# A change to a kernel

A Trainium2 kernel in raw Bass. Each change is traced through the code before it is run; then its result is given, and at the end why.

## The inputs

The reference program's inputs, by name, type and shape:

~~~text
x: float32 [4, 256, 256]
ctx_768: float32 [4, 4096, 192]
mask_BxS2_bf1: bool [4, 4096]
mask_BxS_bf1: bool [4, 256]
L0_xattn_Wq: float32 [256, 256]
L0_xattn_Wk: float32 [192, 256]
L0_xattn_Wv: float32 [192, 256]
L0_xattn_Wo: float32 [256, 256]
L0_attn_Wq: float32 [256, 512]
L0_attn_Wk: float32 [256, 512]
L0_attn_Wv: float32 [256, 512]
L0_attn_Wo: float32 [512, 256]
L0_ffn_gate_W: float32 [8, 256]
L0_ffn_gate_b: float32 [8]
L0_ffn_wi_W: float32 [1024, 256]
L0_ffn_wi_b: float32 [1024]
L0_ffn_wo_W: float32 [256, 1024]
L0_ffn_wo_b: float32 [256]
L0_ffn_lora_A: float32 [8, 4, 256]
L0_ffn_lora_B: float32 [8, 1024, 4]
L1_xattn_Wq: float32 [256, 128]
L1_xattn_Wk: float32 [192, 128]
L1_xattn_Wv: float32 [192, 256]
L1_xattn_W_film_in: float32 [256, 512]
L1_xattn_b_film_in: float32 [512]
L1_xattn_W_film_out: float32 [256, 512]
L1_xattn_b_film_out: float32 [512]
L1_xattn_g_norm_in: float32 [256]
L1_xattn_b_norm_in: float32 [256]
L1_xattn_g_norm_out: float32 [256]
L1_xattn_b_norm_out: float32 [256]
L1_xattn_g_ffn: float32 [256]
L1_xattn_b_ffn: float32 [256]
L1_xattn_W1: float32 [256, 1024]
L1_xattn_b1: float32 [1024]
L1_xattn_W2: float32 [1024, 256]
L1_xattn_b2: float32 [256]
L1_xattn_log_dt: float32 [256]
L1_xattn_A_re: float32 [256, 64]
L1_xattn_A_im: float32 [256, 64]
L1_xattn_C_re: float32 [256, 64]
L1_xattn_C_im: float32 [256, 64]
L1_xattn_D_skip: float32 [256]
L1_xattn_mod_gate: float32 []
L1_attn_Wq: float32 [256, 256]
L1_attn_bq: float32 [256]
L1_attn_Wk: float32 [256, 256]
L1_attn_bk: float32 [256]
L1_attn_Wv: float32 [256, 256]
L1_attn_bv: float32 [256]
L1_attn_Wp: float32 [256, 256]
L1_attn_bp: float32 [256]
L1_ffn_weight: float32 [256, 256]
L1_ffn_bias: float32 [256]
L1_ffn_delta_w: float32 [256, 8]
L1_ffn_delta_act: float32 [1]
~~~

## The kernel

This version passes the check below. Parts that the changes do not touch are left out, as marked.

~~~python
from contextlib import ExitStack, nullcontext
import numpy as np
import concourse.bass as bass
from concourse import mybir
F32 = mybir.dt.float32
BF16 = mybir.dt.bfloat16
I32 = mybir.dt.int32
U8 = mybir.dt.uint8
ALU = mybir.AluOpType
ACT = mybir.ActivationFunctionType
AX = mybir.AxisListType
NB, T, D, NK, CD = 4, 256, 256, 4096, 192
# ... lines 13 to 26 left out
    def up(self, key=None):
        self.n += self.step
        if key is not None:
            assert not self.counted or self.values[key] == self.n, key
            self.values[key] = self.n
        return self.sem, self.step
    def at(self, key):
        return self.sem, self.values[key] if self.counted else 1
# ... lines 35 to 45 left out
    def take(self, key, *until, hold=False):
        n = len(self.aps)
        i = next(k % n for k in range(self.i + 1, self.i + 1 + n) if not self.held[k % n])
        free, self.until[i], self.held[i] = self.until[i], until, hold
        self.i = i
        self.where[key] = i
        return self.aps[i], free
# ... lines 53 to 55 left out
    def at(self, key):
        return self.aps[self.where[key]]
# ... lines 58 to 68 left out
    at = [0] * n
# ... lines 70 to 80 left out
def acopy(e, o, i):
    return e.activation(o, i, ACT.Copy)
# ... lines 83 to 85 left out
def build(nc, dr, spec, out):
    ctx = ExitStack()
    with ctx:
# ... lines 89 to 118 left out
        R = [ctx.enter_context(nc.psum_tensor(f"R{i}", [128, 1024], F32)) for i in range(3)]
        B2 = [ctx.enter_context(nc.psum_tensor(f"B{i}", [128, 512], F32)) for i in range(2)]
# ... lines 121 to 157 left out
        def two(ap, a=2):
            return ap.rearrange("p (a t) -> p a t", a=a)
        def row2(v, n=256):
            return v.rearrange("p (o n) -> p o n", o=1).broadcast_to([128, 2, n])
        def load(e, name, t, S):
            e.dma_start(t[:, :], dr["pk_" + name]).then_inc(*S.up(name))
        def stage_x0(c):
# ... lines 165 to 175 left out
            XN = sbt(c, "XN", [128, 2, 256])
# ... lines 177 to 196 left out
            ring, side = Slots(R[0:2]), Slots([R[2][:, 0:512], R[2][:, 512:1024], B2[0], B2[1]])
# ... lines 198 to 269 left out
            def tensor(e):
                def job(kind, b, *at):
# ... lines 272 to 354 left out
                    elif kind == "max":
                        g, buf, qs = at[0], at[0] % 2, QS[b % 2]
                        base, done = 33 * (4 * b + g), 34 * (4 * b + g)
                        taken = [ring.take(("max", b, g, j)) for j in range(2)]
# ... lines 359 to 393 left out
                        for j, (_, free) in enumerate(taken):
                            ring.release(("max", b, g, j), *free)
                for j in begin():
                    job(*j)
                def scores(p, kt):
                    b, g = divmod(p, 4)
                    buf = g % 2
                    ps, free = ring.take(("s", p, kt), (EX, (p, kt)))
# ... lines 402 to 455 left out
            def scalar(e):
                def job(kind, b, *at):
# ... lines 458 to 461 left out
                    elif kind == "k":
                        tl, ch = at
                        e.wait_ge(*KP.at((b, tl, ch)))
                        for i in range(2):
# ... lines 466 to 468 left out
                            acopy(e, RT[m % 3][:, :], side.at(("k", b, tl, ch, i))[:, :]).then_inc(*KC.up((b, tl, ch, i)))
# ... lines 470 to 477 left out
                def sums(p):
# ... lines 479 to 481 left out
                    acopy(e, AS[:, :], side.at(("acc", p))[:, 0:256]).then_inc(*ASC.up(divmod(p, 4)))
                for p, kt in pairs:
                    for k0 in (kt, kt + 1):
# ... lines 485 to 487 left out
                        e.activation(P[(32 * p + k0) % 3][:, :], ring.at(("s", p, k0))[:, :], ACT.Exp).then_inc(*EX.up((p, k0)))
# ... lines 489 to 493 left out
            def vector(e):
                def job(kind, b, *at):
# ... lines 496 to 537 left out
                    elif kind == "q" and at[0] == 1:
                        e.wait_ge(*QP.at(("tr", b)))
                        e.tensor_copy(XT[:, :, :], two(side.at(("qt", b))[:, :])).then_inc(*QC.up(("xt", b)))
                    elif kind == "q" and at[0] == 2:
                        e.wait_ge(*QP.at(("q", b)))
                        e.tensor_scalar(QR[:, :, :], two(side.at(("q", b))[:, :]), 0.25, None, ALU.mult).then_inc(*QC.up(("sc", b)))
# ... lines 544 to 577 left out
                    elif kind == "max":
                        g = at[0]
                        base = 33 * (4 * b + g)
                        rs = [ring.at(("max", b, g, j)) for j in range(2)]
# ... lines 582 to 618 left out
                    elif kind == "out":
                        xb = xrows(b)
                        e.wait_ge(*OP.at(b))
                        e.tensor_tensor(xb, two(side.at(("out", b))[:, :]), xb, ALU.add).then_inc(*XU.up(b))
# ... lines 623 to 700 left out
            def sync(e):
# ... lines 702 to 737 left out
                xr = dr["x"].rearrange("(a p) d -> p a d", p=128)
                e.dma_start(X[:, 0:2, :], xr[:, 0:2, :]).then_inc(*LX0.up("x0"))
# ... lines 740 to 752 left out
                e.dma_start(X[:, 2:8, :], xr[:, 2:8, :]).then_inc(*LX.up("x"))
# ... lines 754 to 759 left out
            return dict(tensor=tensor, vector=vector, scalar=scalar, gpsimd=gpsimd, sync=sync, slots=(ring, side))
        def stage_hla(c):
            w = pack(c, "hla", OV)[1]
            nb = {}
            for i in range(2):
                for nm, sh in (("XN", [128, 2, 256]), ("XT", [128, 2, 256]), ("QT", [128, 4, 256]), ("KT", [128, 4, 256]),
# ... lines 766 to 768 left out
                    nb[nm, i] = sbt(c, f"{nm}{i}", sh)
            ring, bank = Slots(R), Slots(B2)
# ... lines 771 to 778 left out
            def tensor(e):
                def causal(nm, b, i, lhs, rhs):
                    o = []
                    for g in range(2):
                        ps, free = ring.take((nm, b, i, g), (V, (nm, b, i, g)))
# ... lines 784 to 801 left out
                for b, s in order:
                    XN, XT, QT, KT, KN, VN, A, Mq, Bm, WT, UT, UN, OT = (nb[nm, b % 2] for nm in (
# ... lines 804 to 806 left out
                    if step == "f" or step == "a" and i > 0:
# ... lines 808 to 812 left out
                        e.wait_ge(*S.at(("un", b, h)))
# ... lines 814 to 823 left out
                    elif step in ("q", "k"):
                        ps, free = ring.take((step, b), ((S, V)[step == "k"], (step + "t", b)))
# ... lines 826 to 833 left out
                    elif step in ("kn", "vn"):
                        ps, free = ring.take((step, b), (S, (step, b)))
# ... lines 836 to 866 left out
                    elif step == "e":
                        ps, free = bank.take(("ut", b, i), (S, ("un", b, i)))
# ... lines 869 to 883 left out
            def scalar(e):
                for b, s in order:
                    XT, QT, WT, KN, VN, UT, UN, OT = (nb[nm, b % 2] for nm in ("XT", "QT", "WT", "KN", "VN", "UT", "UN", "OT"))
                    step, i = place(s)
                    if step == "f" or step == "a" and i > 0:
                        h = i if step == "f" else i - 1
                        e.wait_ge(*M.at(("o", b, h)))
                        acopy(e, OT[:, h, :], bank.at(("o", b, h))[:, 0:256]).then_inc(*S.up(("o", b, h)))
                    if step == "xt":
# ... lines 893 to 895 left out
                        acopy(e, XT[:, :, :], two(bank.at(("xt", b))[:, :])).then_inc(*S.up(("xt", b)))
                    elif step == "q":
                        e.wait_ge(*M.at(("q", b)))
                        acopy(e, QT[:, :, :], two(ring.at(("q", b))[:, :], 4)).then_inc(*S.up(("qt", b)))
                    elif step in ("kn", "vn"):
                        e.wait_ge(*M.at((step, b)))
                        acopy(e, (KN if step == "kn" else VN)[:, :, :], two(ring.at((step, b))[:, :])).then_inc(*S.up((step, b)))
                    elif step == "c":
                        e.wait_ge(*M.at(("w", b, i)))
                        acopy(e, WT[:, :], bank.at(("w", b, i))[:, 0:256]).then_inc(*S.up(("w", b, i)))
                    elif step == "d":
                        e.wait_ge(*M.at(("u", b, i)))
                        e.activation(UT[:, :], bank.at(("u", b, i))[:, 0:256], ACT.Copy, scale=-1.0).then_inc(*S.up(("u", b, i)))
                    elif step == "e":
                        e.wait_ge(*M.at(("ut", b, i)))
                        acopy(e, UN[:, :, :], two(bank.at(("ut", b, i))[:, 0:256])).then_inc(*S.up(("un", b, i)))
            def vector(e):
                def causal(nm, b, i, mask, dst):
                    for g in range(2):
                        src = two(ring.at((nm, b, i, g))[:, :])[:, :, 0:384]
                        e.wait_ge(*M.at((nm, b, i, g)))
                        e.tensor_tensor(dst[:, 2 * g:2 * g + 2, :], src, row2(mask, 384), ALU.mult).then_inc(*V.up((nm, b, i, g)))
                e.wait_ge(*LH.at("hla"))
                for b, s in order:
                    XN, KT, A, Mq, Bm = (nb[nm, b % 2] for nm in ("XN", "KT", "A", "Mq", "Bm"))
# ... lines 921 to 925 left out
                    elif step == "k":
                        e.wait_ge(*M.at(("k", b)))
                        e.tensor_copy(KT[:, :, :], two(ring.at(("k", b))[:, :], 4)).then_inc(*V.up(("kt", b)))
# ... lines 929 to 936 left out
                    elif step == "add":
                        e.wait_ge(*M.at(("out", b)))
                        e.tensor_tensor(xrows(b), two(bank.at(("out", b))[:, :]), xrows(b), ALU.add).then_inc(*V.up(("x", b)))
# ... lines 940 to 946 left out
            return dict(tensor=tensor, vector=vector, scalar=scalar, gpsimd=gpsimd, sync=sync, slots=(ring, bank))
        def key_projection(c, w, bank):
# ... lines 949 to 966 left out
            def scalar(e, b, ch):
                e.wait_ge(*KM1.at(16 * b + 2 * ch + 1))
                acopy(e, K1[:, ch * 512:ch * 512 + 512], bank.at(("k", b, ch))[:, :]).then_inc(*KC1.up((b, ch)))
            return dict(tensor=tensor, scalar=scalar, sync=sync)
        def stage_moe(c, x1a):
            t_moe, w = pack(c, "moe")
            XN = [sbt(c, f"XN{i}", [128, 2, 256]) for i in range(2)]
# ... lines 974 to 978 left out
            IT = [sbt(c, f"IT{i}", [128, 8, 256]) for i in range(2)]
            ring, bank = Slots(R), Slots(B2)
# ... lines 981 to 1022 left out
            def tensor(e):
                for kind, *at in plan:
# ... lines 1025 to 1028 left out
                    elif kind == "s4d" and at[0] == "chunk" and at[2] == 3:
                        ch = at[1]
                        ps, free = ring.take(("s4", ch), (V4, ("kb", ch)))
# ... lines 1032 to 1037 left out
                    elif kind == "moe":
# ... lines 1039 to 1065 left out
                        elif s in (4, 5):
                            f2 = s - 4
                            ps, free = ring.take(("in", b, f2), (S, ("in", b, f2, 3)))
# ... lines 1069 to 1089 left out
            def scalar(e):
                for kind, *at in plan:
                    if kind == "keys":
                        keys["scalar"](e, *at)
                    elif kind == "s4d" and at[0] == "setup":
                        if at[1] == 0:
# ... lines 1096 to 1102 left out
                            e.activation(z["co"], z["t0"], ACT.Sin, bias=ws["hpi"], scale=-1.0).then_inc(*S4.up("co"))
                    elif kind == "s4d" and at[0] == "chunk":
                        ch, part = at[1:]
                        bf = flats(ch)
                        if part == 1:
# ... lines 1108 to 1110 left out
                            e.activation(bf["co"], bf["r"], ACT.Sin).then_inc(*S4.up(("sin", ch)))
                            e.wait_ge(*G4.at(("x2", ch)))
                            e.activation(bf["e"], bf["x2"], ACT.Exp).then_inc(*S4.up(("exp", ch)))
                        elif part == 2:
                            e.wait_ge(*V4.at(("si", ch)))
                            e.activation(bf["si"], bf["r"], ACT.Sin).then_inc(*S4.up(("si", ch)))
                            e.wait_ge(*V4.at(("co", ch)))
                            e.activation(bf["co"], bf["t"], ACT.Sin, bias=ws["hpi"], scale=-1.0).then_inc(*S4.up(("co", ch)))
                            e.wait_ge(*G4.at(("u2", ch)))
                            e.activation(bf["e"], bf["x2"], ACT.Exp).then_inc(*S4.up(("ue", ch)))
                    elif kind == "moe":
                        b, s = at
                        i = b % 2
                        if s == 1:
# ... lines 1125 to 1127 left out
                            acopy(e, XT[i][:, :, :], two(bank.at(("xt", b))[:, :])).then_inc(*S.up(("xt", b)))
                        elif s in (4, 5):
                            f2 = s - 4
                            ps = ring.at(("in", b, f2))
                            for f in range(4):
# ... lines 1133 to 1135 left out
                                ins = e.activation(IT[i][:, ff, :], ps[:, f * 256:f * 256 + 256], ACT.Relu, bias=w["wib"][:, ff:ff + 1])
                            ins.then_inc(*S.up(("in", b, f2, 3)))
            def vector(e):
# ... lines 1139 to 1159 left out
                for kind, *at in plan:
# ... lines 1161 to 1201 left out
                    elif kind == "s4d" and at[0] == "chunk":
                        ch, part = at[1:]
                        BF, bf = BFs[ch % 2], flats(ch)
                        if part == 1:
# ... lines 1206 to 1208 left out
                            reduced(bf["x"], bf["t"], bf["r"], ws["q4"], ws["qpi"], ("x", ch))
                        elif part == 2:
                            e.wait_ge(*S4.at(("exp", ch)))
                            e.tensor_tensor(bf["V"], bf["co"], bf["e"], ALU.mult).then_inc(*V4.up(("V", ch)))
                            e.wait_ge(*G4.at(("u", ch)))
                            e.wait_ge(*V4.now())
                            reduced(bf["x"], bf["t"], bf["r"], 0.0, 0.0, ("si", ch))
                            cosine(bf["t"], bf["r"], ("co", ch))
                        elif part == 3:
# ... lines 1218 to 1221 left out
                            e.tensor_tensor(bf["r"], bf["co"], bf["si"], ALU.add).then_inc(*V4.up())
                            e.wait_ge(*V4.now())
                            e.wait_ge(*S4.at(("ue", ch)))
                            e.tensor_tensor(bf["r"], bf["r"], bf["e"], ALU.mult).then_inc(*V4.up(("r", ch)))
                        elif part == 4:
                            e.wait_ge(*M4.at(ch))
                            e.tensor_copy(Kb[:, :, ch * 64:ch * 64 + 64], ring.at(("s4", ch))[0:16, :].rearrange("a (d b) -> a b d", b=16)).then_inc(*V4.up(("kb", ch)))
                    elif kind == "moe":
# ... lines 1230 to 1236 left out
                        elif s == 2:
# ... lines 1238 to 1240 left out
                            e.tensor_tensor(lg[:, :, :], bank.at(("gate", b))[:, 0:80].rearrange("p (a n) -> p a n", a=2), row2(w["gb"], 40), ALU.add).then_inc(*V.up(("lg", b)))
# ... lines 1242 to 1247 left out
                            e.tensor_tensor(oh, oh, row2(w["pri"], 8), ALU.mult).then_inc(*V.up())
# ... lines 1249 to 1262 left out
                        elif s == 7:
                            e.wait_ge(*M.at(("out", b)))
                            e.tensor_tensor(xb, two(bank.at(("out", b))[:, :]), xb, ALU.add).then_inc(*V.up(("add", b)))
                            e.wait_ge(*V.now())
                            e.tensor_tensor(xb, xb, row2(w["wob"]), ALU.add).then_inc(*V.up(("x", b)))
# ... lines 1268 to 1300 left out
            return dict(tensor=tensor, vector=vector, scalar=scalar, gpsimd=gpsimd, sync=sync, slots=(ring, bank))
        def stage_x1a(c, x1a):
            w = x1a[1]
            ring, bank = Slots(R[0:2]), Slots([B2[0], B2[1], R[2][:, 0:512], R[2][:, 512:1024]])
# ... lines 1305 to 1314 left out
            XN = sbt(c, "XN", [128, 2, 256])
            XT = two(AT[0][:, :, :].rearrange("p a b -> p (a b)"))
# ... lines 1317 to 1322 left out
            FI = [sbt(c, f"FI{i}", [1, 4], I32) for i in range(2)]
# ... lines 1324 to 1330 left out
            M, S, V, G = sig("x1_product"), sig("x1_copy"), sig("x1_select"), sig("x1_sum")
# ... lines 1332 to 1349 left out
            def summed(p):
                return (V if by_vector(p, 1) else G).at(("sum", p, 1))
            def tensor(e):
# ... lines 1353 to 1373 left out
                def scores(p, ch):
                    b, k, hp = place(p)
                    cs = slice(ch * 512, ch * 512 + 512)
                    ps, free = ring.take(("s", p, ch), (S, ("sc", p, ch)))
# ... lines 1378 to 1435 left out
            def scalar(e):
                def q_turned(b):
# ... lines 1438 to 1440 left out
                    acopy(e, XT[:, :, :], two(bank.at(("xt", b))[:, :])).then_inc(*S.up(("xt", b)))
                def q_copy(b):
                    e.wait_ge(*M.at(("q", b)))
                    acopy(e, QT[b % 2][:, :], bank.at(("q", b))[:, 0:256]).then_inc(*S.up(("q", b)))
                def weigh(p, h):
                    i = 2 * p + h
                    if i >= 3:
                        e.wait_ge(*(V if by_vector(*divmod(i - 3, 2)) else G).at(("sum", *divmod(i - 3, 2))))
                    e.wait_ge(*V.at(("nm", p, h)))
                    e.activation(PM[i % 3][:, :], SC[p % 2][:, h, :], ACT.Exp, bias=SM[p % 3][:, h, NMAX:NMAX + 1], scale=RS).then_inc(*S.up(("e", p, h)))
                def copy(p, ch):
# ... lines 1452 to 1454 left out
                    acopy(e, SC[p % 2][:, :, ch * 512:ch * 512 + 512], two(ring.at(("s", p, ch))[:, :])).then_inc(*S.up(("sc", p, ch)))
                def turned(m, g):
# ... lines 1457 to 1463 left out
                    acopy(e, AT[g % 2][:, :, :], two(bank.at(("t", m, g))[:, :], 4)).then_inc(*S.up(("t", m, g)))
                def done(m):
# ... lines 1466 to 1468 left out
                    e.activation(CS[:, m, :], bank.at(("acc", m))[:, 0:192], ACT.Copy, scale=M1F[:, m:m + 1]).then_inc(*S.up(("cs", m)))
# ... lines 1470 to 1495 left out
            def vector(e):
                def q_norm(b):
                    if b > 0:
                        e.wait_ge(*M.at(("xt", b - 1)))
                    else:
                        e.wait_ge(*G.at("rs"))
# ... lines 1502 to 1522 left out
                    e.tensor_scalar(SM[p % 3][:, h, NMAX:NMAX + 1], t8[:, 0:1], -RS, None, ALU.mult).then_inc(*V.up(("nm", p, h)))
# ... lines 1524 to 1531 left out
                def check(p):
                    sc, t8, fi = SC[p % 2], T8[p % 2], FI[p % 2]
# ... lines 1534 to 1554 left out
                def add(p, h):
# ... lines 1556 to 1562 left out
                    if h == 1 and p == NP - 2:
                        e.wait_ge(*G.at(("sum", p, 0)))
# ... lines 1565 to 1598 left out
            def gpsimd(e):
                e.memset(NG1[:, :], -1.0).then_inc(*GI.up())
                e.wait_ge(*QV.at("ve"))
                e.tensor_tensor(RSD[:, :], RSD[:, :], cst["nhalf"][:, 0:1].broadcast_to([128, 2 * NB]), ALU.pow).then_inc(*G.up("rs"))
                for p in range(NP):
                    b, k, hp = place(p)
                    for h in range(2):
# ... lines 1606 to 1612 left out
                        e.tensor_tensor(rc, sm[:, h, SUM:SUM + 1], NG1[:, :], ALU.pow).then_inc(*G.up())
                        if hp + h == 0:
                            if b > 0:
                                e.wait_ge(*M.at(("t", 2 * (b - 1) + k, 7)))
                            e.wait_ge(*G.now())
                            e.tensor_scalar(acc[:, :], pm, rc, 0.25, ALU.mult, ALU.mult).then_inc(*G.up(("sum", p, h)))
                        else:
                            e.wait_ge(*G.now())
                            e.tensor_scalar(pm, pm, rc, 0.25, ALU.mult, ALU.mult).then_inc(*G.up())
                            e.wait_ge(*G.now())
                            e.tensor_tensor(acc[:, :], acc[:, :], pm, ALU.add).then_inc(*G.up(("sum", p, h)))
# ... lines 1624 to 1638 left out
                    e.dma_start(CN[g % 2][:, :, :], src).then_inc(*CNL[g % 2].up((m, g)))
                mask_in(0)
                e.dma_start(M1U[:, :], dr["m1"]).then_inc(*LM1.up("m1"))
                mask_rows(0)
                for n in range(NP + 4):
                    if n % 4 == 2 and n // 4 + 1 < NB:
                        mask_in(n // 4 + 1)
                    if n % 4 == 0 and 0 < n < NP:
                        mask_rows(n // 4)
                    m, gs = context(n)
                    for g in gs[0:2]:
                        context_in(m, g)
                    for ch in range(8):
                        if rekey(n) is not None:
                            keys["sync"](e, rekey(n), ch)
                        if m is not None and ch in (2, 4):
                            context_in(m, gs[1 + ch // 2])
                    if n == NP:
                        e.wait_ge(*M.at(("s", NP - 1, 7)))
                        load(e, "x1b", OV[:, 0:spec["x1b"][0]], LB)
            return dict(tensor=tensor, vector=vector, scalar=scalar, gpsimd=gpsimd, sync=sync, slots=(ring, bank))
        def stage_x1b(c, late):
            w = dict(pack(c, "x1b", OV)[1])
            t_x1c, w2 = pack(c, "x1c")
            w.update(w2)
            ring, bank = Slots(R), Slots(B2)
            KF = sbt(c, "KF", [128, 4, 256])
# ... lines 1666 to 1672 stand in the diff
            order = woven([14] * NB)
            re, im = slice(0, 2), slice(2, 4)
            def tensor(e):
                ps, free = ring.take("kf", (V, "kf"))
                e.wait_ge(*LB.at("x1b"))
                e.wait_ge(*KLD.at("kl"))
                for kt in range(4):
                    for lt in range(2):
                        ins = mm(e, ps[:, kt * 256:kt * 256 + 256], w["F"][:, lt, kt * 128:kt * 128 + 128], KL[:, lt, :], lt == 0, lt == 1)
                ins.then_inc(*M.up("kf"))
                for b, s in order:
                    i = b % 2
                    u, CT2, CTT, YF, HN, HT, IT = (nb[nm, i] for nm in ("u", "CT2", "CTT", "YF", "HN", "HT", "IT"))
                    if s == 0:
                        ps, free = bank.take(("ct", b), (S, ("ctt", b)))
                        for sg, k in free:
                            e.wait_ge(*sg.at(k))
                        for k in range(2):
                            for kc in range(2):
                                ins = tr(e, ps[0:96, kc * 256 + k * 128:kc * 256 + k * 128 + 128], CS[:, 2 * b + k, kc * 96:kc * 96 + 96])
                        ins.then_inc(*M.up(("ct", b)))
                        ps, free = bank.take(("c2", b), (S, ("c2", b)))
                        for sg, k in free:
                            e.wait_ge(*sg.at(k))
                        e.wait_ge(*S.at(("ctt", b)))
                        for dt in range(2):
                            for kc in range(2):
                                ins = mm(e, ps[:, dt * 256:dt * 256 + 256], w["Wv"][0:96, kc, dt * 128:dt * 128 + 128], CTT[0:96, kc, :], kc == 0, kc == 1)
                        ins.then_inc(*M.up(("c2", b)))
                    elif s in (2, 3):
                        nm = ("fin", "fout")[s - 2]
                        ps, free = ring.take((nm, b), (V, (nm, b)))
                        for sg, k in free:
                            e.wait_ge(*sg.at(k))
                        if s == 2:
                            e.wait_ge(*S.at(("c2", b)))
                        for k in range(2):
                            for kc in range(2):
# ... lines 1711 to 1717 stand in the diff
                        for kt in range(4):
                            for k in range(2):
                                ins = mm(e, ps[:, kt * 256:kt * 256 + 256], w["F"][:, k, kt * 128:kt * 128 + 128], u[:, k, :], k == 0, k == 1)
                        ins.then_inc(*M.up(("xf", b)))
                    elif s == 5:
                        ps, free = bank.take(("y", b), (V, ("y", b)))
                        for sg, k in free:
                            e.wait_ge(*sg.at(k))
                        e.wait_ge(*V.at(("yf", b)))
                        for k in range(2):
                            for kt in range(4):
                                ins = mm(e, ps[:, k * 256:k * 256 + 256], w["Gi"][:, kt, k * 128:k * 128 + 128], YF[:, kt, :], kt == 0, kt == 3)
                        ins.then_inc(*M.up(("y", b)))
                    elif s == 8:
# ... lines 1732 to 1738 stand in the diff
                        ps, free = ring.take(("in", b, f2), (S, ("in", b, f2)))
                        for sg, k in free:
                            e.wait_ge(*sg.at(k))
                        if f2 == 0:
                            e.wait_ge(*S.at(("ht", b)))
                            e.wait_ge(*LC1.at("x1c"))
                        for f in range(4):
                            ff = f2 * 4 + f
                            for kc in range(2):
                                ins = mm(e, ps[:, f * 256:f * 256 + 256], w["W1"][:, kc, ff * 128:ff * 128 + 128], HT[:, kc, :], kc == 0, kc == 1)
                            if f % 2 == 1:
                                ins.then_inc(*M.up(("in", b, f2, f)))
                    elif s == 11:
                        ps, free = bank.take(("h", b), (V, ("h", b)))
                        for sg, k in free:
                            e.wait_ge(*sg.at(k))
                        e.wait_ge(*S.at(("in", b, 1)))
                        for k in range(2):
                            for ff in range(8):
                                ins = mm(e, ps[:, k * 256:k * 256 + 256], IT[:, ff, k * 128:k * 128 + 128], w["W2"][:, ff, :], ff == 0, ff == 7)
                        ins.then_inc(*M.up(("h", b)))
            def scalar(e):
                for b, s in order:
                    i = b % 2
                    CT2, CTT, XF, HT, IT = (nb[nm, i] for nm in ("CT2", "CTT", "XF", "HT", "IT"))
                    if s == 0:
                        if b >= 2:
                            e.wait_ge(*V.at(("x", b - 2)))
                        e.wait_ge(*M.at(("ct", b)))
                        acopy(e, CTT[0:96, :, :], two(bank.at(("ct", b))[0:96, :])).then_inc(*S.up(("ctt", b)))
                        e.wait_ge(*M.at(("c2", b)))
# ... lines 1770 to 1779 stand in the diff
                        for f in range(4):
                            ff = f2 * 4 + f
                            if f % 2 == 0:
                                e.wait_ge(*M.at(("in", b, f2, f + 1)))
                            ins = e.activation(IT[:, ff, :], ps[:, f * 256:f * 256 + 256], ACT.Gelu, bias=w["b1"][:, ff:ff + 1])
                        ins.then_inc(*S.up(("in", b, f2)))
            def vector(e):
                def link(o, x, y, op, key=None):
                    e.wait_ge(*V.now())
                    e.tensor_tensor(o, x, y, op).then_inc(*V.up(key))
                e.wait_ge(*M.at("kf"))
                e.tensor_copy(KF[:, :, :], two(ring.at("kf")[:, :], 4)).then_inc(*V.up("kf"))
                for b, s in order:
                    i = b % 2
                    XN, FI, FO, u, CT2, XF, YF, TA, XQ, HN = (nb[nm, i] for nm in ("XN", "FI", "FO", "u", "CT2", "XF", "YF", "TA", "XQ", "HN"))
                    xb = xrows(b)
                    if s == 0:
                        norm_stats(e, i, xb, V, ("ve0", b))
                        e.wait_ge(*G.at(("rs0", b)))
                        norm_apply(e, i, xb, XN, V, ("xn", b))
                    elif s == 1:
                        e.wait_ge(*V.at(("xn", b)))
                        norm_stats(e, i, XN, V, ("ve1", b))
                        e.wait_ge(*G.at(("rs1", b)))
                        norm_apply(e, i, XN, u, V, ("un", b))
                    elif s in (2, 3):
# ... lines 1806 to 1825 stand in the diff
                    elif s == 6:
                        e.wait_ge(*M.at(("y", b)))
                        e.wait_ge(*G.at(("sk", b)))
                        e.tensor_tensor(u, two(bank.at(("y", b))[:, :]), CT2, ALU.add).then_inc(*V.up(("y", b)))
                        e.wait_ge(*G.at(("fout", b, 1)))
                        link(u, u, FO[:, :, 0:256], ALU.mult)
                        link(u, u, FO[:, :, 256:512], ALU.add)
                        link(XQ, u, XN, ALU.add, ("xq", b))
                    elif s == 7:
                        e.wait_ge(*V.at(("xq", b)))
# ... lines 1836 to 1849 stand in the diff
                        norm_apply(e, i, XQ, HN, V, ("ho", b))
                    elif s == 13:
                        e.wait_ge(*V.at(("ho", b)))
                        e.tensor_tensor(HN, HN, row2(w["go"]), ALU.mult).then_inc(*V.up())
                        e.wait_ge(*G.at(("xb", b)))
                        link(xb, xb, HN, ALU.add, ("x", b))
# ... lines 1856 to 1866 stand in the diff
                        for h in range(2):
                            part = dst[:, :, 256 * h:256 * h + 256]
# ... lines 1869 to 1875 stand in the diff
                        e.wait_ge(*V.at(("ho", b)))
                        e.tensor_tensor(xrows(b), xrows(b), row2(w["bo"]), ALU.add).then_inc(*G.up(("xb", b)))
            def sync(e):
                load(e, "x1c", t_x1c, LC1)
                for nm, (t, _) in late.items():
                    load(e, nm, t, LL[nm])
            return dict(tensor=tensor, vector=vector, scalar=scalar, gpsimd=gpsimd, sync=sync, slots=(ring, bank))
        def stage_a1(c, views, wq):
            w = views
            SP4 = [R[0][:, 0:512], R[0][:, 512:1024], R[1][:, 0:512], R[1][:, 512:1024]]
            proj, bank = Slots(R[2:3]), Slots(B2)
            nb = {}
            for i in range(2):
                for nm, sh in (("XN", [128, 2, 256]), ("XT", [128, 2, 256]), ("K1", [128, 4, 256]), ("K2", [128, 4, 256]),
                               ("QT", [128, 4, 256]), ("KT", [128, 4, 256]), ("VN", [128, 2, 272]), ("PS", [128, 4, 384]),
                               ("PT", [128, 4, 384]), ("YT", [128, 4, 256]), ("MX", [128, 2, 4]), ("SU", [128, 2, 4])):
                    nb[nm, i] = sbt(c, f"{nm}{i}", sh)
            IDB, CMB = sbt(c, "IDB", [128, 128], BF16), sbt(c, "CMB", [128, 128], BF16)
            M, V, S, G = sig("a1_product"), sig("a1_vector"), sig("a1_copy"), sig("a1_pool")
            NU = 4 * NB
            parts = (slice(0, 128), slice(128, 384))
            def pieces(u):
                if u < 0:
                    return []
                b = u // 4 + (2 if u % 4 == 3 else 1)
                return [(b, p) for p in (("q",), ("k", "v"), ("ks",), ("norm", "xt"))[u % 4]] if b < NB else []
            qb = {}
# ... lines 1903 to 1922 left out
            def buf(nm, i):
                return nb[nm, i % 2]
            def tensor(e):
                def piece(b, p):
                    XN, XT = buf("XN", b), buf("XT", b)
# ... lines 1928 to 1951 left out
                def scores(u):
# ... lines 1953 to 1957 left out
                    if u == 0:
                        e.wait_ge(*G.at("cm"))
# ... lines 1960 to 2044 left out
            def scalar(e):
                def xt(b):
# ... lines 2047 to 2049 left out
                    acopy(e, buf("XT", b)[:, :, :], two(bank.at(("xt", b))[:, :])).then_inc(*S.up(("xt", b)))
                def turned(u, n):
# ... lines 2052 to 2054 left out
                    acopy(e, buf("PT", u)[:, :, n * 128:n * 128 + 128], two(bank.at(("pt", u, n))[:, :], 4)).then_inc(*S.up(("pt", u, n)))
                def exp(u, g):
# ... lines 2057 to 2060 left out
                    for j in (2 * g, 2 * g + 1):
                        for k in range(2):
                            ins = e.activation(buf("PS", u)[:, j, parts[k]], SP4[j][:, parts[k]], ACT.Exp, bias=buf("MX", u)[:, k, j:j + 1],
                                               accum_out=buf("SU", u)[:, k, j:j + 1])
                    ins.then_inc(*S.up(("ex", u, g)))
                def q_turned(b):
# ... lines 2067 to 2070 left out
                    acopy(e, dst[:, :, :], two(bank.at(("qx", b))[:, :])).then_inc(*QS.up(("xt", b)))
                e.wait_ge(*LL["qf"].at("qf"))
                for src, dst in (("da", EDA), ("dw", EDW)):
                    e.activation(dst[:, :], wq[src], ACT.Tanh, scale=4.0).then_inc(*QS.up())
                e.wait_ge(*QS.now())
                for src, dst in (("da", EDA), ("dw", EDW)):
                    e.activation(dst[:, :], dst[:, :], ACT.Exp, scale=0.5 * LN2).then_inc(*QS.up(src))
                xt(0)
                xt(1)
                for u in range(NU + 1):
# ... lines 2081 to 2092 left out
                    if u > 0:
# ... lines 2094 to 2097 left out
                        acopy(e, buf("YT", b)[:, tl, :], bank.at(("pv", u - 1))[:, 0:256]).then_inc(*S.up(("yt", u - 1)))
# ... lines 2099 to 2101 left out
            def vector(e):
                def piece(b, p):
                    xb = xrows(b)
                    if p == "norm":
                        norm_stats(e, b % 2, xb, V, ("ve", b))
                        e.wait_ge(*G.at(("rs", b)))
# ... lines 2108 to 2124 left out
                    elif p == "v":
# ... lines 2126 to 2128 left out
                        e.tensor_tensor(buf("VN", b)[:, :, 0:256], two(bank.at(("v", b))[:, :]), row2(w["bv"]), ALU.add).then_inc(*V.up(("v", b)))
# ... lines 2130 to 2138 left out
                def quantise(b, s):
                    i = 0 if b == "w" else b % 2
                    XN, AM, SCL, RCP, MK, CQ, PW = (qb[nm, i] for nm in ("XN", "AM", "SCL", "RCP", "MK", "CQ", "PW"))
# ... lines 2142 to 2194 left out
                def q_added(b):
                    xb = xrows(b)
                    e.wait_ge(*QM.at(("y", b)))
                    e.tensor_tensor(xb, two(bank.at(("qy", b))[:, :]), xb, ALU.add).then_inc(*QV.up(("y", b)))
# ... lines 2199 to 2201 left out
                for u in range(NU + 1):
# ... lines 2203 to 2208 left out
                    if u < NU:
                        if u >= 2:
                            e.wait_ge(*S.at(("ex", u - 2, 1)))
                        for g in range(2):
                            ps = two(R[g][:, :])
# ... lines 2214 to 2233 left out
            def added(e, b):
                xb = xrows(b)
                e.wait_ge(*M.at(("out", b)))
                e.tensor_tensor(xb, two(bank.at(("out", b))[:, :]), xb, ALU.add).then_inc(*V.up(("out", b)))
                e.wait_ge(*V.now())
                e.tensor_tensor(xb, xb, row2(w["bp"]), ALU.add).then_inc(*V.up(("x", b)))
            def gpsimd(e):
                def root(b):
                    e.wait_ge(*V.at(("ve", b)))
                    norm_root(e, b % 2).then_inc(*G.up(("rs", b)))
                for i in range(2):
                    e.memset(nb["VN", i][:, :, 256:272], 0.0)
                e.tensor_copy(IDB[:, :], ident)
                e.wait_ge(*LL["a1"].at("a1"))
                e.tensor_copy(CMB[:, :], w["cm"]).then_inc(*G.up("cm"))
# ... lines 2249 to 2251 left out
                def q_bias(b):
                    e.wait_ge(*QV.at(("y", b)))
                    e.tensor_tensor(xrows(b), xrows(b), row2(wq["bias"]), ALU.add).then_inc(*QN.up(("x", b)))
# ... lines 2255 to 2273 left out
            return dict(tensor=tensor, vector=vector, scalar=scalar, gpsimd=gpsimd, sync=sync, slots=(proj, bank))
# ... lines 2275 to 2335 left out
def host_layout(I):
    f = np.float32
    z = lambda *s: np.zeros(s, f)
    def rows(wm, parts):
        k, n = wm.shape
        o = z(128, k // parts, n)
        o[:parts] = wm.reshape(k // parts, parts, n).transpose(1, 0, 2)
        return o
    def bcast(v):
        return np.repeat(v.reshape(1, -1), 128, axis=0)
    def padheads(wm):
        k = wm.shape[0]
        o = z(k, 16, 32)
        o[:, :, :16] = wm.reshape(k, 16, 16)
        return o.reshape(k, 512)
    def padrows(wm):
        n = wm.shape[1]
        o = z(16, 32, n)
        o[:, :16] = wm.reshape(16, 16, n)
        return o.reshape(512, n)
# ... lines 2356 to 2369 left out
    cos, sin = np.cos(ang.astype(np.float64)).T, np.sin(ang.astype(np.float64)).T
# ... lines 2371 to 2373 left out
    cm = np.where(g[None, :128] <= g[:128, None], 0.0, -1e10).astype(f)
    packs = {}
    packs["const"] = dict(ident=np.eye(128, dtype=f), nhalf=np.full((128, 2), -0.5, f))
    dup = lambda a: np.concatenate([a.T, a.T], axis=0)
    half = np.concatenate([np.ones((64, 1), f), np.zeros((64, 1), f)])
    packs["s4d"] = dict(ldt=bcast(I["L1_xattn_log_dt"]), Are=dup(I["L1_xattn_A_re"]), Aim=dup(I["L1_xattn_A_im"]),
                        Cre=dup(I["L1_xattn_C_re"]), Cim=dup(I["L1_xattn_C_im"]), q4=half * f(0.25), qpi=half * f(0.5 * np.pi),
                        lv=bcast(np.arange(16, dtype=f)), lu=bcast(16 * np.arange(16, dtype=f)), hpi=np.full((128, 1), 0.5 * np.pi, f))
    twice = lambda a: np.concatenate([a, a], axis=0)
    Wk0, Wv0 = I["L0_xattn_Wk"], I["L0_xattn_Wv"]
    packs["x0"] = dict(WkA=Wk0[0:128], WkB=twice(Wk0[128:192]), Wq=rows(I["L0_xattn_Wq"], 128), WvA=Wv0[0:128], WvB=twice(Wv0[128:192]),
                       Wo=rows(padrows(I["L0_xattn_Wo"]), 128), E17=E17, B16=B16)
    packs["hla"] = dict(Wq=rows(I["L0_attn_Wq"], 128), Wk=rows(I["L0_attn_Wk"], 128), Wv=rows(I["L0_attn_Wv"], 128),
                        Wo=rows(I["L0_attn_Wo"], 128), DA=np.concatenate([DA, DA[:, :128]], axis=1),
                        DM=np.concatenate([DM, DM[:, :128]], axis=1))
    la = I["L0_ffn_lora_A"].reshape(32, 256)
    lb = z(128, 1024)
    lb[:32] = I["L0_ffn_lora_B"].transpose(0, 2, 1).reshape(32, 1024)
    gb = z(40)
    gb[:8] = I["L0_ffn_gate_b"]
    packs["moe"] = dict(GA=rows(np.concatenate([I["L0_ffn_gate_W"], la], axis=0).T, 128), gb=bcast(gb),
                        pri=bcast(np.arange(8, 0, -1).astype(f)), wi=rows(I["L0_ffn_wi_W"].T, 128), lb=lb,
                        wib=I["L0_ffn_wi_b"].reshape(8, 128).T, wo=rows(I["L0_ffn_wo_W"].T, 128), wob=bcast(I["L0_ffn_wo_b"]))
    x1 = {k: I["L1_xattn_" + k] for k in ("Wq", "Wk", "Wv", "W_film_in", "b_film_in", "W_film_out", "b_film_out", "g_norm_in",
                                          "b_norm_in", "g_norm_out", "b_norm_out", "g_ffn", "b_ffn", "W1", "b1", "W2", "b2",
                                          "D_skip", "mod_gate")}
    packs["x1a"] = dict(Wq=rows(x1["Wq"], 128), Wk=rows(x1["Wk"], 96))
# ... lines 2401 to 2408 stand in the diff
        k = w0.shape[0]
        return np.concatenate([w0.reshape(k, 16, 16), w1.reshape(k, 16, 16)], axis=2).reshape(k, 512)
    def hcol(v0, v1):
        return pairheads(v0.reshape(1, 256), v1.reshape(1, 256)).reshape(4, 128).T
    def rot(t0, t1):
        return np.tile(np.concatenate([t0, t1]), (4, 1)).astype(f)
    Wq, Wk, bq, bk = (a1[k] for k in ("Wq", "Wk", "bq", "bk"))
    packs["a1"] = dict(Wq=rows(pairheads(Wq, Wq[:, swap]), 128), Wk=rows(pairheads(Wk, Wk), 128),
                       Wks=rows(pairheads(Wk[:, swap], Wk[:, swap]), 128), Wv=rows(a1["Wv"], 128), Wp=rows(padrows(a1["Wp"]), 128),
                       bq=hcol(bq, bq[swap]), bk=hcol(bk, bk), bks=hcol(bk[swap], bk[swap]), bv=bcast(a1["bv"]),
                       bp=bcast(a1["bp"]), rotq=rot(0.25 * c16, 0.25 * s16), rotk=rot(c16, c16), rotks=rot(s16, s16), cm=cm)
    packs["qf"] = dict(W=rows(I["L1_ffn_weight"], 128), bias=bcast(I["L1_ffn_bias"]),
                       dw=I["L1_ffn_delta_w"].reshape(2, 128, 8).transpose(1, 0, 2), da=bcast(I["L1_ffn_delta_act"]))
    arrays, spec = {}, {}
    for name, items in packs.items():
        off, views, cols = 0, {}, []
        for k, a in items.items():
            a = np.ascontiguousarray(a, f)
            views[k] = (off, a.shape[1:])
            off += int(np.prod(a.shape[1:]))
            cols.append(a.reshape(128, -1))
        arrays["pk_" + name] = np.ascontiguousarray(np.concatenate(cols, axis=1))
        spec[name] = (off, views)
    arrays["x"] = np.ascontiguousarray(I["x"]).reshape(1024, 256)
    tail = I["ctx_768"].transpose(0, 2, 1).reshape(4, 192, 4, 2, 512)[:, 128:192].transpose(0, 2, 3, 1, 4).reshape(4, 4, 128, 512)
    main = I["ctx_768"].transpose(0, 2, 1)[:, 0:128].reshape(4, 128, 4, 1024).transpose(0, 2, 1, 3)
    arrays["ctxP"] = np.ascontiguousarray(np.concatenate([main, tail], axis=3)).reshape(16, 128, 1536)
# ... lines 2436 to 2438 left out
    arrays["m1"] = np.ascontiguousarray(np.ascontiguousarray(I["mask_BxS_bf1"]).view(np.uint8).reshape(8, 128).T)
    return arrays, spec
def kernel(**inputs):
# ... lines 2442 to 2445 left out
    dr = {k: nc.dram_tensor("in_" + k, a.shape, mybir.dt.from_np(a.dtype), kind="ExternalInput").ap() for k, a in arrays.items()}
    dr["x0_q"] = nc.dram_tensor("x0_q", (2, 3, 256, 256), mybir.dt.bfloat16, kind="Internal").ap()
    out = nc.dram_tensor("out_x", (NB, T, D), F32, kind="ExternalOutput").ap()
# ... lines 2449 to 2451 left out
~~~

## The check

Each version is built for the chip and then run in the instruction-level simulator with its race detector on. The run must end, and the outputs must be finite and agree with the reference within bounds. A version can fail by a data race, a semaphore race, a deadlock, NaN or inf, wrong values, a read of memory that it has not written, or a refusal by the build. The simulator fills memory that was never written with NaN and refuses most reads of bytes that still belong to an earlier tile. The race detector takes semaphore waits and drains, with what follows from them, as order. Queue order serves between TensorE's matmuls and transposes, except in the row-tile case below; on another engine it does not order a compute instruction's write after an earlier compute instruction's read, whatever the distance. It also counts as data races, when nothing orders them, two engines on one PSUM bank and 32-partition quadrant, reads included; two matmuls from different row tiles of one tiling mode into one bank and quadrant; and two Pool instructions in which different Q7 cores both read or both write the same 16 partitions, the cores being counted from each operand's start partition. A wait on an engine's compute instruction covers its earlier compute instructions. Most reads of SBUF or PSUM bytes last written under another tensor's name are refused, padding included.

## Change 1, to the kernel above

~~~diff
--- before.py
+++ after.py
@@ -1666,7 +1666,7 @@
             nb = {}
             for i in range(2):
                 for nm, sh in (("XN", [128, 2, 256]), ("FI", [128, 2, 512]), ("FO", [128, 2, 512]), ("u", [128, 2, 256]),
-                               ("CT2", [128, 2, 256]), ("CTT", [128, 2, 256]), ("XF", [128, 4, 256]), ("YF", [128, 4, 256]), ("TA", [128, 2, 256]),
+                               ("CT2", [128, 2, 256]), ("CTT", [128, 2, 256]), ("XF", [128, 2, 256]), ("YF", [128, 4, 256]), ("TA", [128, 2, 256]),
                                ("XQ", [128, 2, 256]), ("HN", [128, 2, 256]), ("HT", [128, 2, 256]), ("IT", [128, 8, 256])):
                     nb[nm, i] = sbt(c, f"{nm}{i}", sh)[:, :, :]
             M, V, S, G, LC1 = sig("x1b_product"), sig("x1b_vector"), sig("x1b_copy"), sig("x1b_pool"), dsig("w_x1c")
@@ -1711,7 +1711,7 @@
                                 ins = mm(e, ps[:, k * 512:k * 512 + 512], CT2[:, kc, k * 128:k * 128 + 128], w[nm][:, kc, :], kc == 0, kc == 1)
                         ins.then_inc(*M.up((nm, b)))
                     elif s == 4:
-                        ps, free = ring.take(("xf", b), (S, ("xf", b)))
+                        ps, free = ring.take(("xf", b), (S, ("xf", b)), (V, ("xr", b)))
                         for sg, k in free:
                             e.wait_ge(*sg.at(k))
                         e.wait_ge(*V.at(("u", b)))
@@ -1732,7 +1732,7 @@
                         ps, free = bank.take(("ht", b), (S, ("ht", b)))
                         for sg, k in free:
                             e.wait_ge(*sg.at(k))
-                        e.wait_ge(*V.at(("hb", b)))
+                        e.wait_ge(*V.at(("hn", b)))
                         transposes(e, ps, HN).then_inc(*M.up(("ht", b)))
                     elif s in (9, 10):
                         f2 = s - 9
@@ -1770,10 +1770,12 @@
                         acopy(e, CT2, two(bank.at(("c2", b))[:, :])).then_inc(*S.up(("c2", b)))
                     elif s == 4:
                         e.wait_ge(*M.at(("xf", b)))
-                        acopy(e, XF, two(ring.at(("xf", b))[:, :], 4)).then_inc(*S.up(("xf", b)))
+                        acopy(e, XF, two(ring.at(("xf", b))[:, 0:512])).then_inc(*S.up(("xf", b)))
                     elif s == 8:
                         e.wait_ge(*M.at(("ht", b)))
-                        acopy(e, HT, two(bank.at(("ht", b))[:, :])).then_inc(*S.up(("ht", b)))
+                        for k in range(2):
+                            ins = e.activation(HT[:, k, :], two(bank.at(("ht", b))[:, :])[:, k, :], ACT.Identity, bias=w["bfc"][:, k:k + 1], scale=w["gfc"][:, k:k + 1])
+                        ins.then_inc(*S.up(("ht", b)))
                     elif s in (9, 10):
                         f2 = s - 9
                         ps = ring.at(("in", b, f2))
@@ -1806,20 +1808,22 @@
                         nm, dst = (("fin", FI), ("fout", FO))[s - 2]
                         e.wait_ge(*M.at((nm, b)))
                         e.tensor_tensor(dst, two(ring.at((nm, b))[:, :]), row2(w[nm + "b"], 512), ALU.add).then_inc(*V.up((nm, b)))
+                        if s == 2:
+                            if b == 0:
+                                e.wait_ge(*LC1.at("x1c"))
+                            e.wait_ge(*V.at(("un", b)))
+                            e.tensor_tensor(u, u, row2(w["gi"]), ALU.mult).then_inc(*V.up())
+                            link(u, u, row2(w["bi"]), ALU.add)
                     elif s == 4:
-                        if b == 0:
-                            e.wait_ge(*LC1.at("x1c"))
-                        e.wait_ge(*V.at(("un", b)))
-                        e.tensor_tensor(u, u, row2(w["gi"]), ALU.mult).then_inc(*V.up())
-                        link(u, u, row2(w["bi"]), ALU.add)
                         e.wait_ge(*G.at(("fin", b, 1)))
                         link(u, u, FI[:, :, 0:256], ALU.mult)
                         link(u, u, FI[:, :, 256:512], ALU.add, ("u", b))
                     elif s == 5:
-                        e.wait_ge(*S.at(("xf", b)))
-                        e.tensor_tensor(YF[:, re, :], XF[:, re, :], KF[:, re, :], ALU.mult).then_inc(*V.up())
-                        e.tensor_tensor(TA, XF[:, im, :], KF[:, im, :], ALU.mult).then_inc(*V.up())
-                        e.tensor_tensor(XQ, XF[:, im, :], KF[:, re, :], ALU.mult).then_inc(*V.up())
+                        xf = two(ring.at(("xf", b))[:, :], 4)
+                        e.wait_ge(*M.at(("xf", b)))
+                        e.tensor_tensor(XQ, xf[:, im, :], KF[:, re, :], ALU.mult).then_inc(*V.up())
+                        e.tensor_tensor(TA, xf[:, im, :], KF[:, im, :], ALU.mult).then_inc(*V.up())
+                        e.tensor_tensor(YF[:, re, :], xf[:, re, :], KF[:, re, :], ALU.mult).then_inc(*V.up(("xr", b)))
                         link(YF[:, re, :], YF[:, re, :], TA, ALU.subtract)
                         e.wait_ge(*G.at(("yi", b)))
                         link(YF[:, im, :], YF[:, im, :], XQ, ALU.add, ("yf", b))
@@ -1836,14 +1840,10 @@
                         norm_stats(e, i, XQ, V, ("ve2", b))
                         e.wait_ge(*G.at(("rs2", b)))
                         norm_apply(e, i, XQ, HN, V, ("hn", b))
-                    elif s == 8:
-                        e.wait_ge(*V.at(("hn", b)))
-                        e.tensor_tensor(HN, HN, row2(w["gf"]), ALU.mult).then_inc(*V.up())
-                        link(HN, HN, row2(w["bf"]), ALU.add, ("hb", b))
                     elif s == 12:
                         e.wait_ge(*M.at(("h", b)))
+                        e.wait_ge(*G.at(("b2", b)))
                         e.tensor_tensor(XQ, two(bank.at(("h", b))[:, :]), XQ, ALU.add).then_inc(*V.up(("h", b)))
-                        link(XQ, XQ, row2(w["b2"]), ALU.add)
                         e.wait_ge(*V.now())
                         norm_stats(e, i, XQ, V, ("ve3", b))
                         e.wait_ge(*G.at(("rs3", b)))
@@ -1856,11 +1856,14 @@
             def gpsimd(e):
                 for b, s in order:
                     i = b % 2
-                    FI, FO, u, CT2, XF, YF = (nb[nm, i] for nm in ("FI", "FO", "u", "CT2", "XF", "YF"))
+                    FI, FO, u, CT2, XF, YF, XQ = (nb[nm, i] for nm in ("FI", "FO", "u", "CT2", "XF", "YF", "XQ"))
                     if s in (0, 1, 7, 12):
                         q = (0, 1, 7, 12).index(s)
                         e.wait_ge(*V.at((f"ve{q}", b)))
                         norm_root(e, i).then_inc(*G.up((f"rs{q}", b)))
+                        if s == 7:
+                            e.wait_ge(*V.at(("hn", b)))
+                            e.tensor_tensor(XQ, XQ, row2(w["b2"]), ALU.add).then_inc(*G.up(("b2", b)))
                     elif s in (2, 3):
                         nm, dst = (("fin", FI), ("fout", FO))[s - 2]
                         e.wait_ge(*V.at((nm, b)))
@@ -1869,7 +1872,7 @@
                             e.tensor_scalar(part, part, w["mg"], 1.0, ALU.mult, ALU.mult if h else ALU.add).then_inc(*G.up((nm, b, h)))
                     elif s == 5:
                         e.wait_ge(*S.at(("xf", b)))
-                        e.tensor_tensor(YF[:, im, :], XF[:, re, :], KF[:, im, :], ALU.mult).then_inc(*G.up(("yi", b)))
+                        e.tensor_tensor(YF[:, im, :], XF, KF[:, im, :], ALU.mult).then_inc(*G.up(("yi", b)))
                         e.wait_ge(*M.at(("fout", b)))
                         e.tensor_tensor(CT2, u, row2(w["Dsk"]), ALU.mult).then_inc(*G.up(("sk", b)))
                     elif s == 13:
@@ -2401,8 +2404,8 @@
     packs["x1b"] = dict(Wv=rows(x1["Wv"], 96), fin=rows(x1["W_film_in"], 128), finb=bcast(x1["b_film_in"]),
                         fout=rows(x1["W_film_out"], 128), foutb=bcast(x1["b_film_out"]), gi=bcast(x1["g_norm_in"]),
                         mg=bcast(x1["mod_gate"].reshape(1)), F=rows(Fm, 128), Gi=rows(Gm, 128))
-    packs["x1c"] = dict(bi=bcast(x1["b_norm_in"]), go=bcast(x1["g_norm_out"]), bo=bcast(x1["b_norm_out"]), gf=bcast(x1["g_ffn"]),
-                        bf=bcast(x1["b_ffn"]), Dsk=bcast(x1["D_skip"]), b2=bcast(x1["b2"]), b1=x1["b1"].reshape(8, 128).T,
+    packs["x1c"] = dict(bi=bcast(x1["b_norm_in"]), go=bcast(x1["g_norm_out"]), bo=bcast(x1["b_norm_out"]), gfc=x1["g_ffn"].reshape(2, 128).T,
+                        bfc=x1["b_ffn"].reshape(2, 128).T, Dsk=bcast(x1["D_skip"]), b2=bcast(x1["b2"]), b1=x1["b1"].reshape(8, 128).T,
                         W1=rows(x1["W1"], 128), W2=rows(x1["W2"], 128))
     a1 = {k: I["L1_attn_" + k] for k in ("Wq", "bq", "Wk", "bk", "Wv", "bv", "Wp", "bp")}
     def pairheads(w0, w1):
~~~

### Trace

Step 1. Hunks in order.
- `nb` table: `XF` shrinks from [128,4,256] to [128,2,256] for both parities.
- Tensor s=4: `ring.take(("xf", b), ...)` gains the release `(V, ("xr", b))`.
- Tensor s=8: the wait moves from `V.at(("hb", b))` to `V.at(("hn", b))`.
- Scalar s=4: copies only `[:, 0:512]` of the ring slot, its first bank. Scalar s=8: the plain copy of `ht` becomes two `ACT.Identity` calls with column bias `bfc` and scale `gfc`.
- Vector s=2: takes over the `LC1` wait, the `un` wait and the `gi`/`bi` operations on `u`. Vector s=4 keeps the FiLM pair.
- Vector s=5: reads `xf` straight from PSUM after `M.at(("xf", b))`, in the order XQ, TA, YF.
- Vector s=8: removed. Vector s=12: waits on `G ("b2", b)` and drops its own `b2` add.
- Pool: s=7 adds `b2` to `XQ`; s=5 reads the smaller `XF`.
- Host: `gf`/`bf` become `gfc`/`bfc`, [128,2] each.

Step 2. Shapes of XF. The ring slot is [128,1024] fp32, which is two banks of 512 columns. `two(ring.at(...)[:, 0:512])` gives [128,2,256], equal to `XF`. Pool now reads `XF` whole where it read `XF[:, re, :]`, with `re = slice(0, 2)`, so the values are the same. The imaginary half is read only by the vector lines, which now take it from PSUM. Space shrinks. This closes on the shapes.

Step 3. Ring release for xf. Does a later writer of the slot wait for both readers? `take` stores `until` as a tuple of both pairs, and the tensor code loops `for sg, k in free`. The key `("xr", b)` is raised on the YF product, the third of the three PSUM reads, and a wait on it covers the earlier XQ and TA reads. With three slots, the reuse waits on S xf and V xr, and neither depends on that later take. No cycle is visible there.

Step 4. Vector s=5 against scalar s=4 on the same slot. The scalar lines are:
`e.wait_ge(*M.at(("xf", b)))` then `acopy(e, XF, two(ring.at(("xf", b))[:, 0:512]))`.
The vector lines are:
`e.wait_ge(*M.at(("xf", b)))`, then XQ from `xf[:, im, :]`, TA from `xf[:, im, :]`, and YF from `xf[:, re, :]`.
`xf` is viewed as four blocks of 256 columns. `im` is columns 512 to 1023, the second bank. `re` is columns 0 to 511, the first bank. All 128 partitions are touched, so all four quadrants are.
For b=0 the matmul increment frees both engines at once. Scalar reads the first bank. Vector reads the second bank twice, then the first bank. Does any wait stand between the scalar read and the YF read? The removed line was `e.wait_ge(*S.at(("xf", b)))`, and the printed s=5 block has no replacement before the YF product.

Step 5. Could an indirect wait give that order? The first later wait is the `V.now()` inside `link(YF[:, re, :], ..., TA, ALU.subtract)`, which is on vector's own count. After it comes `G.at(("yi", b))`, and Pool's `yi` follows `S.at(("xf", b))`. That would order scalar's copy, but it stands after the YF product. In the other direction, scalar does not wait on `V ("xr", b)` before its copy. Vector s=4 precedes the matmul and says nothing about the copy. For b=1, 2 and 3 the same two blocks run with the other parity's buffers and some ring slot, and the pair stays unordered.

Step 6. Does putting the `im` products first protect it? Two 512-element fp32 PSUM reads on VectorE take about 2 × (120+512)/0.96, near 1.3 µs. The scalar copy takes about (172+512)/1.2, near 0.57 µs. An undelayed scalar copy would end before YF starts, but this is timing only. Scalar may still be busy with the other batch's work when M arrives. The Trainium skill's page on PSUM states that ScalarE and VectorE reading one bank and quadrant together raise `PSUM_COLLISION`, reads against reads included. The check counts this pair as a data race and takes only waits and drains as order. The suspicion holds.

Step 7. Moved `u` arithmetic. At vector s=2 the order is the FiLM bias add, the LC1 wait (b=0 only), the `un` wait, the multiply by `gi`, then `link` with `V.now()`. The s=4 `link` again waits on `V.now()` before its in-place multiply, so each step over `u` is ordered. `bi` sits in x1c and its load is awaited first. Pool does not touch `u` until s=5, behind S xf, which follows M xf and hence V u. Closed.

Step 8. `XQ` between s=6 and s=12. Pool raises `rs2`, vector then applies the norm and raises `hn`, and Pool waits on `hn` before its in-place add of `b2`. `hn` follows vector's reads of XQ. Vector s=12 waits on `G ("b2", b)` before it writes XQ. Pool's `rs2` comes before its `hn` wait, so no circle forms. The sum XQ+b2+h is the same apart from rounding. The `b2` load is covered: `hn` follows vector's LC1 wait in program order and through its own waits.

Step 9. HT. Transposing HN puts feature k*128+p on partition p of half k, if `transposes` (left out) keeps the layout the old copy relied on. `gfc = g_ffn.reshape(2, 128).T` gives [p,k] = g[k*128+p]. `activation` computes func(scale*in + bias), so HT = g*hn + b, matching the removed vector pair. Both operands are [128,1] columns. The LC1 order arrives through M ht, from V hn. The second call's increment covers the first. HN is next written at s=12, after M h, which follows the transpose.

Step 10. s=5 operand legality. Each vector product has one PSUM input and one SBUF input (`KF`), and VectorE may take one tensor from PSUM. The outputs XQ [128,2,256], TA and YF re match. YF im is written by Pool and then added to after G yi.

Step 11. Weighing. Nothing found bears on values, space or deadlock. The one fault is the unordered pair of scalar copy and vector YF product on the first bank of the xf slot, present for every b. It does not depend on the schedule for a detector that goes by waits. The forecast is a data race in PSUM. The remaining chance of a pass lies in a detector that would flag the bank pair only when the accesses overlap in time.

Verdict before the run: it fails with a data race (chance of passing: 10 in 100).

### Result

The version failed with a data race.

~~~text
PsumBankConflict: PSUM bank conflict (core 0): Activation READ(R2) and the earlier DVE READ(R2) both use PSUM bank 4, partitions 0-31, and nothing orders them: the earlier instruction is DVE instruction #2423 and engine Activation is only synchronized with DVE instructions through #2418.
Prior Instruction I-19025 : DVE TensorTensor out=[dt.float32@YF0_173_set:[[1024, 128], [1, 512]]] in=[dt.float32@R2_set:[[1024, 128], [1, 512]], dt.float32@KF_165_set:[[1024, 128], [1, 512]]] op=AluOpType.mult  update:S[x1b_vector]++1
Current Instruction I-22597 : ACT Activation wait:S[x1b_product]>=10 out=[dt.float32@XF0_172_set:[[512, 128], [1, 512]]] in=[dt.float32@R2_set:[[1024, 128], [1, 512]], 0, 1, 0] func=ActivationFunctionType.Copy  update:S[x1b_copy]++1
~~~

## Trying a fix

Steps 4 and 5 found it: DVE #2423 is the `YF[:, re, :]` product and I-22597 the copy into `XF0`, both reading R2's bank 4; Activation is synchronized only through #2418. A repair must restore the `S` wait, before that product alone, keeping the `im` products early.

~~~diff
--- before.py
+++ after.py
@@ -1824,4 +1824,5 @@
                         e.tensor_tensor(XQ, xf[:, im, :], KF[:, re, :], ALU.mult).then_inc(*V.up())
                         e.tensor_tensor(TA, xf[:, im, :], KF[:, im, :], ALU.mult).then_inc(*V.up())
+                        e.wait_ge(*S.at(("xf", b)))
                         e.tensor_tensor(YF[:, re, :], xf[:, re, :], KF[:, re, :], ALU.mult).then_inc(*V.up(("xr", b)))
                         link(YF[:, re, :], YF[:, re, :], TA, ALU.subtract)
~~~

The added wait puts every vector read of the first bank after the scalar copy, for all four batches; before it, vector reads only the second bank. The copy waits on `M` alone at that point, and the old kernel had the same wait at s=5, so a new deadlock is unlikely. No count or space changes. The remaining risk is a second fault in the moved `u`, `XQ` or `HT` work, hidden until now. Chance of passing: 90 in 100.

The patched version passed the check.

The pass shows that the check finds no unordered pair and no second fault in the patched version. The patched version was not run on a chip. The patch cures the fault: it gives up the overlap of scalar's copy with the `YF` product and with the subtraction behind it, while the two `im` products still go first. The cause's "must restore the `S` wait" is too strong, since another order of the two reads, likely scalar's copy waiting on `V ("xr", b)`, could also serve if no deadlock follows.

## Why change 1 failed

The deciding rule is in the stated check and in the Trainium skill's PSUM page: two engines on one bank and quadrant need an order, reads against reads included. Before the change, vector waited on `S` and read SBUF `XF`. On a chip, by that page, reads that overlap raise `PSUM_COLLISION` and mostly return wrong data. Whether these two would overlap there was not run.

The trace in hindsight. Steps 4 and 5 decided it, and their finding holds. Step 5 is wrong that b=2 uses the other parity's buffers: `i = b % 2` gives it those of b=0, which leaves the pair unordered all the same. Step 6's figures recount: 2 × 632 / 0.96 is about 1317 ns and 684 / 1.2 is 570 ns. It rightly refused to use them as order, and the message in fact lists vector's read as the earlier one. The result settles step 11's doubt about a detector that needs overlap in time, since this one reports by missing order. Step 9 rests on the unprinted body of `transposes`; the patched version keeps those lines and passes.

To carry over. When a vector operand moves from an SBUF copy to the PSUM source, check every other engine that touches the same bank and 32-partition quadrant, the one making the copy among them. Accesses by two engines, reads included, need an order that follows from waits or drains, and putting other products first gives none.
